# Cross-attention with layer norms, then a top-2 mixture-of-experts feed-forward layer

A Trainium2 kernel in raw Bass, and a series of changes to it. Each change is traced through the code, then its result is given.

The kernel walks over tiles of 128 tokens, and in slot t each engine works on different stages of neighbouring tiles: layer norm, Q/K/V projection, scores, softmax, output projection, second layer norm, and router logits. The Tensor engine writes eight PSUM banks that the stages share. `bank[4]` carries the attention output, the transposed rows, the logits and the rank sums, while `bank[7]` carries V, the output projection and later an expert result. The Scalar and Vector engines evacuate the banks, and normalised rows in `xr` are scattered to `xs` by expert. After the tile slots, a loop over blocks of 256 routed rows runs the expert MLPs and adds the results into `out`. Counting semaphores order the work, most of them raised once per finished item and awaited at a value computed from the slot or block number.

## The inputs

The reference program's inputs, by name, type and shape:

~~~text
x: float32 [64, 128, 256]
ctx_1024: float32 [64, 128, 256]
L0_xattn_W_q: float32 [256, 256]
L0_xattn_b_q: float32 [256]
L0_xattn_W_k: float32 [256, 256]
L0_xattn_b_k: float32 [256]
L0_xattn_W_v: float32 [256, 256]
L0_xattn_b_v: float32 [256]
L0_xattn_W_out: float32 [256, 256]
L0_xattn_b_out: float32 [256]
L0_ffn_W1: float32 [8, 256, 1024]
L0_ffn_b1: float32 [8, 1024]
L0_ffn_W2: float32 [8, 512, 256]
L0_ffn_b2: float32 [8, 256]
L0_ffn_Wr: float32 [256, 8]
L0_ffn_br: float32 [8]
~~~

## The kernel

This version passes the check below. Parts that the changes do not touch are left out, as marked.

~~~python
import math
from contextlib import ExitStack
import concourse.bass as bass
from concourse import mybir
F32 = mybir.dt.float32
F32R = mybir.dt.float32r
BF16 = mybir.dt.bfloat16
I32 = mybir.dt.int32
U32 = mybir.dt.uint32
ALU = mybir.AluOpType
ACT = mybir.ActivationFunctionType
AX_X = mybir.AxisListType.X
P = 128
D = 256
KC = D // P
H = 16
DH = D // H
E = 8
TOPK = 2
F = 512
FC = F // P
EPS = 1e-5
SCALE = DH ** -0.5
GB = 4
LB = 8
HC = 4
NCH = H // HC
ROW = 272
TOK, GATE = D, D + 1
EB = 2 * P
ET = EB // P
C_ID, C_TRI, C_ONE, C_I8, C_BASE, C_THR, C_BLK, C_T8, C_P, C_PAR, C_END = 0, 128, 256, 384, 392, 400, 464, 608, 672, 673, 675
C_BQ, C_BK, C_BV, C_WR, C_ALL = 675, 677, 679, 681, 700
DT = 32
LG, RK, CN = D, D + 32, D + 96
M = 16
def sizes(NB):
    T = NB * P
    REG = T + EB
    NBLK = (T * TOPK + E * (EB - 1)) // EB
    return T, REG, NBLK
def moe_layer(nc, x, ctxT, wqT, wkT, wvT, woT, bo, w1, b1, w2, b2, br, cst, out):
    NB = x.shape[0]
    T, REG, NT = sizes(NB)
    NI = NB // LB
    U = 4
    NTURN = -(-NT // U)
    NTH = T // EB
    HM = FC // 2
    EARLY = NB * 3 // 4
    assert NB % LB == 0 and NI >= 3 and M % U == 0 and EARLY % GB == 0
    assert (EARLY * P * TOPK - E * (EB - 1)) // EB >= M
    xs = nc.dram_tensor("routed_rows", (E * REG + EB, ROW), F32, kind="Internal").ap()
    def real(t):
        return 0 <= t < NB
    def count(t, per=1, done=None):
        return t * per + (per if done is None else done)
    def groups(t, per=1):
        return (t // GB + 1) * per
    def pairs(t, per=1):
        return (t // 2 + 1) * per
    def blk(i, u):
        return i * U + u
    def has(i, u):
        return not isinstance(i, int) or 0 <= i * U + u < NT
    def upto(i, u, per=1, done=None):
        return i * (U * per) + (u * per + (per if done is None else done))
    def upto2(i, u):
        return i * (U // 2 * 16) + (u // 2 + 1) * 16
    def turns(eng, slot, begun):
        for b in range(begun, M):
            slot(b // U, b % U)
        with eng.Fori(M // U, NTURN - 1) as i:
            for u in range(U):
                slot(i, u)
        for u in range(NT - U * (NTURN - 1)):
            slot(NTURN - 1, u)
    with ExitStack() as ctx:
        def sem(name):
            return ctx.enter_context(nc.semaphore(name))
        def sb(name, shape, dt):
            return ctx.enter_context(nc.sbuf_tensor(name, shape, dt))
        def overlaid(name, first, second):
            pair, need = [], 0
            for tiles in (first, second):
                with ExitStack() as part:
                    pair.append([part.enter_context(nc.sbuf_tensor(*tile)) for tile in tiles])
# ... lines 88 to 90 left out
        bank = [ctx.enter_context(nc.psum_tensor(f"bank{i}", [P, 512], F32)) for i in range(8)]
# ... lines 92 to 227 left out
        def _(sp):
            def load_x(t):
                if real(t - LB):
                    sp.wait_ge(s_xn, count(t - LB))
                sp.dma_start(x_in[:, t % LB, :], x[t]).then_inc(s_ldx[t % LB], 16)
            def load_c(g):
                if g >= 2:
                    sp.wait_ge(s_clo, KC * (g - 1))
                sp.dma_start(c_in[:, g % 2], ctxT[g]).then_inc(s_ldc[g % 2], 16)
            def before():
# ... lines 238 to 244 left out
                for dst, b in ((bob, bo), (brb, br)):
                    sp.dma_start(dst[:], b.rearrange("(o n) -> o n", o=1).to_broadcast([P, b.shape[0]])).then_inc(s_w, 16)
                for t in range(LB, LB + 6):
                    load_x(t)
                load_c(2)
            def slot(t):
                if real(t - 3):
                    sp.wait_ge(s_x2, count(t - 3))
                    sp.dma_start(out[(t - 3) * P:(t - 2) * P, :], x2[:, (t - 3) % 2, :]).then_inc(s_x2d[(t - 3) % 2], 16)
                if real(t - 1):
                    if real(t - 3):
                        sp.wait_ge(s_xb, count(t - 3))
                    sp.dma_start(xres[:, (t - 1) % 2, :], x[t - 1]).then_inc(s_ldr[(t - 1) % 2], 16)
                if real(t + 14):
                    load_x(t + 14)
                if t % GB == 0 and real(t + 3 * GB):
                    load_c(t // GB + 3)
                if real(t):
                    sp.wait_ge(s_mT, count(t))
                    for part in range(2):
                        sp.dma_start(nmr[part:part + 97:32, t % 2, :],
                                     nmT[H * part:H * (part + 1), t % 2, :]).then_inc(s_mrow[t % 2], 16)
# ... lines 267 to 280 left out
            def expert_slot(i, u):
                if has(i, u + 2):
                    if isinstance(i, int) and blk(i, u + 2) == M:
                        sp.wait_ge(s_tab, 2)
                        sp.wait_ge(s_sc, 16 * TOPK * NB)
                        sp.wait_ge(s_pd, 16 * E)
                    load_w1(i, u + 2)
                    load_rows(i, u + 2)
# ... lines 289 to 312 left out
            turns(sp, expert_slot, GB + 1)
        @block.tensor
        def _(pe):
            mm = nc.tensor.matmul
            def split3(dst, a_hi, a_lo, b_hi, b_lo):
                n = len(a_hi)
                for c in range(n):
                    mm(dst, a_hi[c], b_hi[c], start=(c == 0), stop=False)
                    mm(dst, a_hi[c], b_lo[c], start=False, stop=False)
                    last = mm(dst, a_lo[c], b_hi[c], start=False, stop=(c == n - 1))
                return last
            def to_T(t, bk):
                pe.wait_ge(s_xn, count(t))
                for c in range(KC):
                    last = nc.tensor.transpose(bk[:, c * P:(c + 1) * P], xn[:, t % LB, c * P:(c + 1) * P], ident)
                last.then_inc(s_xT, 1)
            def qk_proj(g, o, bk):
                par = g % 2
                if o == 0:
                    pe.wait_ge(s_xl, GB * (g + 1))
                if o == 2:
                    pe.wait_ge(s_clo, KC * (g + 1))
                w, c0, src = (0 if o < 2 else 1), (o % 2) * P, (0 if o < 2 else KC)
                split3(bk[:, :],
                       [w_hi[w][:, c, c0:c0 + P] for c in range(KC)], [w_lo[w][:, c, c0:c0 + P] for c in range(KC)],
                       [t_hi[:, par, src + c, :] for c in range(KC)], [t_lo[:, par, src + c, :] for c in range(KC)]
                       ).then_inc(s_qk, 1)
            def v_proj(t, bk):
                q, par = t % GB, (t // GB) % 2
                pe.wait_ge(s_clo, KC * (t // GB + 1))
                sl = slice(q * P, (q + 1) * P)
                split3(bk[:, 0:D],
                       [t_hi[:, par, KC + c, sl] for c in range(KC)], [t_lo[:, par, KC + c, sl] for c in range(KC)],
                       [w_hi[2][:, c, :] for c in range(KC)], [w_lo[2][:, c, :] for c in range(KC)]
                       ).then_inc(s_vm, 1)
            def scores(t):
# ... lines 349 to 354 left out
                for c in range(KC):
                    for b in range(NCH):
                        rows = slice(32 * b, 32 * (b + 1))
                        last = mm(bank[b][:, c * 2 * P:(c + 1) * 2 * P].rearrange("p (e n) -> p e n", e=2),
                                  q_T[c][rows, :], kT[rows, par, c, :, sl], start=True, stop=True)
                        if c == KC - 1:
                            last.then_inc(s_s, 1)
            def scores_T(t):
# ... lines 363 to 365 left out
                if real(t + 1):
                    pe.wait_ge(s_mx, count(t + 1, NCH))
                else:
                    pe.wait_ge(s_exp, count(t - 1, NCH))
                for b in range(NCH):
                    mm(bank[b][:, :], ones_bf[32 * b:32 * b + 2, :], nmr[32 * b:32 * b + 2, t % 2, :], start=True, stop=False)
                for r in range(HC):
                    c, e = r // 2, r % 2
                    for b in range(NCH):
                        rows = slice(32 * b, 32 * (b + 1))
                        last = mm(bank[b][:, r * P:(r + 1) * P], kT[rows, par, c, e, sl], q_T[c][rows, :],
                                  start=False, stop=(r == HC - 1))
                        if r == HC - 1:
                            last.then_inc(s_st, 1)
            def pv(t, b):
                pe.wait_ge(s_exp, count(t, NCH, b + 1))
                if b == 0:
                    pe.wait_ge(s_v, count(t))
                    if t == 0:
                        pe.wait_ge(s_bo, 1)
                    if real(t - 1):
                        pe.wait_ge(s_ct, count(t - 1))
                    if real(t - 3):
                        pe.wait_ge(s_lgt, count(t - 3))
                    if t % GB == 0 and real(t - 8):
                        pe.wait_ge(s_tp, groups(t - 8))
                    if t == EARLY + 4:
                        pe.wait_ge(s_cr, 1)
                for r in range(HC):
                    last = mm(bank[4][32 * r:32 * r + 32, b * P:(b + 1) * P], va[:, t % LB, HC * b + r, :],
                              pT[:, b, r * P:(r + 1) * P], start=True, stop=True)
                last.then_inc(s_pv, 1)
            def before():
                pe.wait_ge(s_const, 16)
                for q in range(GB):
                    to_T(q, bank[q])
                pe.wait_ge(s_wl, 2)
                for o in range(4):
                    qk_proj(0, o, bank[4 + o])
                for q in range(GB):
                    pe.wait_ge(s_xl, q + 1)
                    to_T(GB + q, bank[q])
                pe.wait_ge(s_wl, 4)
                for q in range(GB):
                    pe.wait_ge(s_ev, q + 1)
                    v_proj(q, bank[4 + q])
                pe.wait_ge(s_v, GB)
                pe.wait_ge(s_xl, LB)
            def squares_and_out(t):
                q = t % GB
                if real(t - 4):
                    pe.wait_ge(s_n2, count(t - 4))
                    pe.wait_ge(s_ct, min(t - 1, NB))
                    if not real(t - 2):
                        pe.wait_ge(s_lgt, count(t - 5))
                        if q == 2 and real(t - 10):
                            pe.wait_ge(s_tp, groups(t - 10))
                    for c in range(KC):
                        last = nc.tensor.transpose(bank[4][:, c * P:(c + 1) * P],
                                                   xr[:, (t - 4) % LB, c * P:(c + 1) * P], ident)
                    last.then_inc(s_t3, 1)
                if real(t - 3):
                    pe.wait_ge(s_cl, count(t - 3))
                    pe.wait_ge(s_v, min(t + 4, NB))
                    split3(bank[7][:, 0:D], [ch[:, c, :] for c in range(KC)], [cl[:, c, :] for c in range(KC)],
                           [w_hi[3][:, c, :] for c in range(KC)], [w_lo[3][:, c, :] for c in range(KC)]
                           ).then_inc(s_out, 1)
            def ranks_and_logits(t):
                q = t % GB
                if q == 1 and real(t - 9):
                    pe.wait_ge(s_carry, groups(t - 9, GB + 1))
                    pe.wait_ge(s_ct, min(t - 1, NB))
                    if real(t - 4):
                        pe.wait_ge(s_nT, count(t - 4))
                    if t - 9 in (EARLY - GB, NB - GB):
                        mm(bank[4][:, CN:CN + E], ones_bf[:], cm[:, GB, :], start=True, stop=True).then_inc(s_cnt, 1)
                    mm(bank[4][:, RK:RK + GB * E], tri_bf[:], mask[:].rearrange("p b e -> p (b e)"), start=True, stop=False)
                    mm(bank[4][:, RK:RK + GB * E], ones_bf[:], cm[:, 0:GB, :].rearrange("p b e -> p (b e)"),
                       start=False, stop=True).then_inc(s_rk, 1)
                if real(t - 4):
                    pe.wait_ge(s_nT, count(t - 4))
                    for c in range(KC):
                        last = mm(bank[4][:, LG:LG + E], nT[:, c, :], wrs[:, c, :], start=(c == 0), stop=(c == KC - 1))
                    last.then_inc(s_lg, 1)
            def keep_warm(n):
                for _ in range(n):
                    mm(bank[6][:, 0:D], w_hi[3][:, 0, 0:P], w_hi[3][:, 0, :], start=True, stop=True)
            def slot(t):
                q, g = t % GB, t // GB + 1
                if real(t):
                    scores(t)
                if t == 0:
                    to_T(LB, bank[6])
                    pe.wait_ge(s_bvr, 1)
                    for c in range(KC):
                        last = mm(bank[4][:, 0:D], ct[:, c].rearrange("p t m -> p (t m)"), w_in[:, 3, c, :],
                                  start=(c == 0), stop=(c == KC - 1))
                    last.then_inc(s_bvo, 1)
                    pe.wait_ge(s_set, 1)
                    pe.wait_ge(s_ones, 1)
                if real(GB * g):
                    if real(t - 1):
                        pe.wait_ge(s_mT, count(t - 1))
                    qk_proj(g, q, bank[5])
                squares_and_out(t)
                ranks_and_logits(t)
                if 60 <= t <= NB:
                    keep_warm(8)
                if real(t - 1):
                    scores_T(t - 1)
                if real(t + 4):
                    if real(t - 3):
                        pe.wait_ge(s_x2, count(t - 3))
                    else:
                        pe.wait_ge(s_v, t + 4)
                    v_proj(t + 4, bank[7])
                if real(t):
                    pe.wait_ge(s_nm, count(t))
                    pe.wait_ge(s_ev, min(GB + t + 1, NB))
                    nc.tensor.transpose(bank[5][0:2 * H, 0:P // 2].bitcast(BF16),
                                        nm[:].rearrange("p t h -> p (t h)"), id_bf[:]).then_inc(s_mt, 1)
                if 60 <= t <= NB:
                    keep_warm(5)
                if real(t - 1):
                    pv(t - 1, 0)
                    pv(t - 1, 1)
                if real(t + 9):
                    pe.wait_ge(s_xl, t + 9)
                    to_T(t + 9, bank[6])
                if real(t - 1):
                    pv(t - 1, 2)
                    pv(t - 1, 3)
            def rows_T(i, u):
# ... lines 499 to 501 left out
                for c in range(KC):
                    for t in range(ET):
                        last = nc.tensor.transpose(bank[5][:, c * EB + t * P:c * EB + (t + 1) * P],
                                                   xb[:, u % 2, t, c * P:(c + 1) * P], ident)
                last.then_inc(s_bT, 1)
            def up(i, u, bk, half, side):
                k = u % 2
                for m in range(HM):
                    at = side * F + (HM * half + m) * P
                    dst = bk[:, m * EB:(m + 1) * EB]
                    for c in range(KC):
                        mm(dst, w1h[k][:, c, at:at + P], xh[:, k, c, :], start=(c == 0), stop=False)
                        mm(dst, w1h[k][:, c, at:at + P], xl[:, k, c, :], start=False, stop=False)
                        last = mm(dst, w1l[k][:, c, at:at + P], xh[:, k, c, :], start=False, stop=(c == KC - 1))
                return last
            def down(i, u, e):
                pe.wait_ge(s_al, upto(i, u, 2))
                for t in range(ET):
                    if has(i, u - 1):
                        pe.wait_ge(s_yg, upto(i, u - 1, ET, t + 1))
                    dst = bank[6 + t][:, 0:D]
                    for c in range(FC):
                        h, l = (a[:, u % 2, c, t * P:(t + 1) * P] for a in (ah, al))
                        at = e * (FC * D) + c * D
                        mm(dst, h, w2h[:, bass.ds(at, D)], start=(c == 0), stop=False)
                        mm(dst, h, w2l[:, bass.ds(at, D)], start=False, stop=False)
                        last = mm(dst, l, w2h[:, bass.ds(at, D)], start=False, stop=(c == FC - 1))
                    last.then_inc(s_y, 1)
            def expert(i, u):
                return pe.value_load(tab[0:1, 0, bass.ds(blk(i, u), 1)], min_val=0, max_val=E - 1)
# ... lines 532 to 541 left out
            def expert_slot(i, u, between=None):
                up_half(i, u, 0)
                if has(i, u + 1):
                    rows_T(i, u + 1)
                if between is not None:
                    ranks_and_logits(between)
                up_half(i, u, 1)
                if has(i, u - 1):
                    if isinstance(i, int) and blk(i, u) == 1:
                        pe.wait_ge(s_w2l, E // 2)
                        pe.wait_ge(s_w2lp, E)
                        pe.wait_ge(s_x2, NB)
                    down(i, u - 1, expert(i, u - 1))
            def last(i, u):
                down(i, u - 1, expert(i, u - 1))
            before()
            for t in range(NB + 1):
                slot(t)
                if t == 56:
                    pe.wait_ge(s_b1l, 16)
                    pe.wait_ge(s_xl, NB)
                    nc.tensor.transpose(bank[6][:, 0:E * 2 * FC], b1r[:], ident[0:E * 2 * FC, 0:E * 2 * FC]).then_inc(s_b1t, 1)
                if t == NB - 1:
                    pe.wait_ge(s_mT, NB)
                    rows_T(0, 0)
            for k in range(GB + 1):
                if k == 0:
                    keep_warm(8)
                squares_and_out(NB + 1 + k)
                expert_slot(k // U, k % U, NB + 1 + k)
            turns(pe, expert_slot, GB + 1)
            last(NTURN - 1, NT - U * (NTURN - 1))
        @block.scalar
        def _(act):
            def xT_hi(t, bk):
                q, par = t % GB, (t // GB) % 2
                act.wait_ge(s_xT, count(t))
                if q == 0 and real(t - LB):
                    act.wait_ge(s_qk, GB * (t // GB - 1))
                nc.scalar.activation(t_hi[:, par, 0:KC, q * P:(q + 1) * P],
                                     bk[:, 0:D].rearrange("p (c n) -> p c n", c=KC), ACT.Copy).then_inc(s_xh, 1)
            def ctx_hi(g, c):
                act.wait_ge(s_ldc[g % 2], (g // 2 + 1) * 16)
                act.wait_ge(s_vm, GB * (g - 1))
                nc.scalar.activation(t_hi[:, g % 2, KC + c, :], c_in[:, g % 2, c, :], ACT.Copy).then_inc(s_chi, 1)
            def qk_out(g, o, bk):
                par, c = g % 2, o % 2
                act.wait_ge(s_qk, GB * g + o + 1)
                if o == 0 and g >= 3:
                    act.wait_ge(s_st, GB * (g - 2) * NCH)
                if o > 0 and g >= 2:
                    act.wait_ge(s_st, GB * (g - 1) * NCH)
                if o < 2:
                    dst = qT0[:, g % 3, :] if o == 0 else qT1[:, g % 2, :]
                    nc.scalar.activation(dst, bk[:, :], ACT.Identity, bias=bqc[:, c:c + 1]).then_inc(s_ev, 1)
                else:
                    for e in range(2):
                        last = nc.scalar.activation(kT[:, par, c, e, :], bk[:, :], ACT.Identity,
                                                    bias=bke[:, c, e:e + 1], scale=consts[:, C_PAR + e:C_PAR + e + 1])
                    last.then_inc(s_ev, 1)
            def v_rows(t, bk):
# ... lines 603 to 605 left out
                nc.scalar.activation(va[:, t % LB, :, 0:DH], bk[:, 0:D].rearrange("p (h d) -> p h d", h=H),
                                     ACT.Copy).then_inc(s_v, 1)
            def ln1_norm(t):
                k, h = (t // 2) % 2, t % 2
                act.wait_ge(s_rs1, pairs(t))
                if real(t - LB):
                    act.wait_ge(s_xT, count(t - LB))
                nc.scalar.activation(xn[:, t % LB, :], x_in[:, t % LB, :], ACT.Identity,
                                     bias=nb1[:, k, h:h + 1], scale=rs1[:, k, h:h + 1]).then_inc(s_xn, 1)
            def exps(t, b):
                act.wait_ge(s_st, count(t, NCH, b + 1))
                if real(t - 1):
                    act.wait_ge(s_pv, count(t - 1, NCH, b + 1))
                nc.scalar.activation(pT[:, b, :], bank[b][:, :], ACT.Exp, scale=SCALE).then_inc(s_exp, 1)
            def w_part_hi(n):
                act.wait_ge(s_wn[n], 16)
                nc.scalar.activation(w_hi[n], w_in[:, n], ACT.Copy).then_inc(s_wh, 1)
            def before():
                for n, w in enumerate((wqT, wkT, wvT, woT)):
# ... lines 625 to 632 left out
                    xT_hi(q, bank[q])
                w_part_hi(2)
                ln1_norm(4)
                ln1_norm(5)
                w_part_hi(3)
                ln1_norm(6)
                ln1_norm(7)
                act.wait_ge(s_bke, 1)
                for o in range(4):
                    qk_out(0, o, bank[4 + o])
                for q in range(GB):
                    xT_hi(GB + q, bank[q])
                act.wait_ge(s_ones, 1)
                for q in range(GB):
                    v_rows(q, bank[4 + q])
                ln1_norm(LB)
                xT_hi(LB, bank[6])
                ln1_norm(LB + 1)
                act.wait_ge(s_chi, 2 * KC)
            def rows(t):
                act.wait_ge(s_rs2, count(t - 4))
                if real(t - 4 - LB):
                    act.wait_ge(s_free, count(t - 4 - LB))
                nc.scalar.activation(xr[:, (t - 4) % LB, 0:D], x2[:, t % 2, :], ACT.Identity,
                                     bias=nb2[:, t % 2:t % 2 + 1], scale=rs2[:, t % 2:t % 2 + 1]).then_inc(s_n2, 1)
            def slot(t):
                q, g = t % GB, t // GB + 1
                if real(t - 4) and t != NB + 2:
                    rows(t)
                if real(t - 4):
                    act.wait_ge(s_t3, count(t - 4))
                    if real(t - 5):
                        act.wait_ge(s_lg, count(t - 5))
                    nc.scalar.activation(nT[:].rearrange("p c n -> p (c n)"), bank[4][:, 0:D], ACT.Copy).then_inc(s_nT, 1)
                if real(GB * g):
                    qk_out(g, q, bank[5])
                if q == 0 and real(t - 8):
                    act.wait_ge(s_gd, groups(t - 8))
                    nc.scalar.activation(ge[:], gd[:], ACT.Exp).then_inc(s_ge, 1)
                if 60 <= t < 64:
                    w2_hi(2 * (t - 60))
                    w2_hi(2 * (t - 60) + 1)
                if t == NB - 1:
                    w1_hi(0, 0)
                if t == NB:
                    x_hi(0, 0)
                if real(t - 1):
                    for b in range(NCH):
                        exps(t - 1, b)
                if real(t):
                    act.wait_ge(s_mt, count(t))
                    if real(t - 2):
                        act.wait_ge(s_mrow[t % 2], pairs(t - 2, 32))
                    nc.scalar.activation(nmT[:, t % 2, :], bank[5][0:2 * H, 0:P // 2].bitcast(BF16),
                                         ACT.Copy).then_inc(s_mT, 1)
                if real(t - 2):
                    act.wait_ge(s_cT, count(t - 2))
                    if real(t - 3):
                        act.wait_ge(s_out, count(t - 3))
                    nc.scalar.activation(ch[:], cT[:], ACT.Copy).then_inc(s_ch, 1)
                if real(t + 4):
                    v_rows(t + 4, bank[7])
                if real(t + 9):
                    xT_hi(t + 9, bank[6])
                if q % 2 == 0 and real(GB * (g + 1)):
                    ctx_hi(g + 1, q // 2)
                if real(t + 10):
                    ln1_norm(t + 10)
            def w2_hi(e):
                act.wait_ge(s_w2[e], 16)
                if e == 0:
                    act.wait_ge(s_vm, NB)
                sl = slice(e * FC * D, (e + 1) * FC * D)
                nc.scalar.activation(w2h[:, sl], w2l[:, sl].bitcast(F32), ACT.Copy).then_inc(s_w2h, 1)
            def w1_hi(i, u):
                if has(i, u - 2):
                    act.wait_ge(s_g, upto(i, u - 2, 2))
                for c in range(KC):
                    act.wait_ge(s_w1[u % 2][c], upto2(i, u))
                    nc.scalar.activation(w1h[u % 2][:, c, :], w1r[u % 2][:, c, :], ACT.Copy).then_inc(s_w1h, 1)
            def x_hi(i, u):
                act.wait_ge(s_bT, upto(i, u))
                if has(i, u - 2):
                    act.wait_ge(s_g, upto(i, u - 2, 2))
                nc.scalar.activation(xh[:, u % 2].rearrange("p c n -> p (c n)"), bank[5][:, :], ACT.Copy).then_inc(s_bh, 1)
            def silu(i, u, half):
                act.wait_ge(s_a, upto(i, u, 2, half + 1))
                act.wait_ge(s_meta, upto(i, u))
                for m in range(HM):
                    c = HM * half + m
                    if has(i, u - 1):
                        act.wait_ge(s_ac, upto(i, u - 1, FC, c + 1))
                    nc.scalar.activation(sa[:, c, :], bank[2 * half][:, m * EB:(m + 1) * EB], ACT.Silu,
                                         bias=b1c[:, u % 2, c:c + 1]).then_inc(s_sa, 1)
            def gated_bias(i, u):
                if isinstance(i, int) and blk(i, u) == 0:
                    act.wait_ge(s_b2, 16)
                act.wait_ge(s_meta, upto(i, u))
# ... lines 731 to 733 left out
                for t in range(ET):
                    nc.scalar.activation(b2g[:, u % 2, t, :], b2r[:, bass.ds(e * D, D)], ACT.Copy,
                                         scale=gt[:, u % U, t:t + 1]).then_inc(s_bg, 1)
            def act_hi(i, u, half):
# ... lines 738 to 740 left out
                sl = slice(HM * half, HM * (half + 1))
                nc.scalar.activation(ah[:, u % 2, sl, :], ac[:, sl, :], ACT.Copy).then_inc(s_ah, 1)
            def first_slot():
                silu(0, 0, 0)
                w1_hi(0, 1)
                silu(0, 0, 1)
                x_hi(0, 1)
                rows(NB + 2)
                act_hi(0, 0, 0)
                gated_bias(0, 0)
                act_hi(0, 0, 1)
            def expert_slot(i, u):
                if has(i, u + 1):
                    w1_hi(i, u + 1)
                silu(i, u, 0)
                act_hi(i, u, 0)
                gated_bias(i, u)
                silu(i, u, 1)
                if has(i, u + 1):
                    x_hi(i, u + 1)
                act_hi(i, u, 1)
# ... lines 762 to 769 left out
            def idle_rows(experts):
                for e in experts:
                    r = act.value_load(prow[0:1, e:e + 1], min_val=0, max_val=E * REG - EB)
                    act.dma_start(xs[bass.ds(r, EB), :].rearrange("(t p) c -> p t c", p=P), pad).then_inc(s_pd, 16)
# ... lines 774 to 790 left out
        def _(dve):
            V = nc.vector
# ... lines 793 to 804 left out
            def xT_lo(t, bk):
                q, par = t % GB, (t // GB) % 2
                dve.wait_ge(s_xh, count(t))
                V.tensor_tensor(t_lo[:, par, 0:KC, q * P:(q + 1) * P], bk[:, 0:D].rearrange("p (c n) -> p c n", c=KC),
                                t_hi[:, par, 0:KC, q * P:(q + 1) * P].bitcast(F32), ALU.subtract).then_inc(s_xl, 1)
            def maxima(t, b):
                dve.wait_ge(s_s, count(t, NCH, b + 1))
                V.tensor_reduce(mx[:, t % 2, HC * b:HC * (b + 1)], bank[b][:, :].rearrange("p (h k) -> p h k", h=HC),
                                AX_X, ALU.max).then_inc(s_mx, 1)
            def top2(t):
                n, b0 = groups(t), t % LB
                dve.wait_ge(s_lgt, count(t + GB - 1))
                for q in range(GB):
                    V.max(mx8[:, q, :], lg[:, b0 + q, :]).then_inc(s_top, 1)
# ... lines 819 to 822 left out
            def onehots(t):
                n = groups(t)
                dve.wait_ge(s_ix, n * GB)
                V.tensor_copy(ixf[:], ix8[:, :, 0:TOPK]).then_inc(s_ixf, 1)
# ... lines 827 to 834 left out
            def carry(t, q):
                if q == 0:
                    dve.wait_ge(s_mask, groups(t))
                    V.tensor_copy(cm[:, 0, :], cm[:, GB, :]).then_inc(s_carry, 1)
                dve.wait_ge(s_carry, groups(t, GB + 1) - (GB - q))
                V.tensor_tensor(cm[:, q + 1, :], cm[:, q, :], mask[:, q, :], ALU.add).then_inc(s_carry, 1)
            def gates(t, step):
# ... lines 842 to 856 left out
            def ranks(t):
                dve.wait_ge(s_rk, groups(t))
                V.tensor_tensor(tpos[:], bank[4][:, RK:RK + GB * E].rearrange("p (b e) -> p b e", b=GB),
                                consts[:, C_BASE:C_BASE + E].rearrange("p (o e) -> p o e", o=1).to_broadcast([P, GB, E]),
                                ALU.add).then_inc(s_tp, 1)
            def dests(t):
                n = groups(t)
                dve.wait_ge(s_tp, n)
                for k in range(TOPK):
                    V.tensor_tensor(dsel[:, :, k, :], oh[:, :, k, :], tpos[:], ALU.mult).then_inc(s_dsel, 1)
            def dest_sums(t):
                n = groups(t)
                dve.wait_ge(s_dsel, TOPK * n)
                V.tensor_reduce(dstf[:], dsel[:], AX_X, ALU.add).then_inc(s_dstf, 1)
            def row_ends(t):
# ... lines 872 to 878 left out
                V.tensor_tensor(xr[:, b0:b0 + GB, GATE:GATE + E], gg[:, :, 0, :], gg[:, :, 1, :], ALU.add)
                V.tensor_copy(xr[:, b0:b0 + GB, TOK].bitcast(I32), tokf[:, b0:b0 + GB]).then_inc(s_route, 1)
                V.tensor_scalar(tokf[:, b0:b0 + GB], tokf[:, b0:b0 + GB], float(LB * P), None, ALU.add)
            def w_part_lo(n):
                dve.wait_ge(s_wh, n + 1)
                V.tensor_tensor(w_lo[n], w_in[:, n], w_hi[n].bitcast(F32), ALU.subtract).then_inc(s_wl, 1)
# ... lines 885 to 917 left out
            def logits_out(t):
                dve.wait_ge(s_lg, count(t))
                V.tensor_tensor(lg[:, t % LB, :], bank[4][:, LG:LG + E], brb[:], ALU.add).then_inc(s_lgt, 1)
            def read_counts(n):
                dve.wait_ge(s_cnt, n)
                V.tensor_copy(cnt[:], bank[4][:, CN:CN + E]).then_inc(s_cr, 1)
# ... lines 924 to 931 left out
            def last_sums(t):
                u = t - 3
                if real(t - 2):
                    dve.wait_ge(s_pv, count(t - 2, NCH))
                    V.transpose(ct[:].rearrange("p b t m -> p (b t m)"), bank[4][:, :]).then_inc(s_ct, 1)
                    dve.wait_ge(s_ct, count(t - 2))
                    V.reciprocal(rs[:], ct[:, :, :, DH]).then_inc(s_rs, 1)
                if t == NB + 1:
                    choices(NB - 8)
                if real(u):
                    dve.wait_ge(s_out, count(u))
                    dve.wait_ge(s_xb, count(u))
                    dve.wait_ge(s_n2, count(u - 2))
                    dve.wait_ge(s_x2d[u % 2], pairs(u - 2, 16))
                    V.tensor_tensor(x2[:, u % 2, :], bank[7][:, 0:D], xrb[:, u % 2, :], ALU.add).then_inc(s_x2, 1)
                if real(t - 2):
                    dve.wait_ge(s_rs, count(t - 2))
# ... lines 949 to 953 left out
                if real(u):
                    dve.wait_ge(s_x2, count(u))
                    V.bn_stats(st2[:], x2[:, u % 2, :]).then_inc(s_st2, 1)
                if real(t - 2):
# ... lines 958 to 983 left out
            def slot(t):
                q = t % GB
                if real(t - 2):
                    dve.wait_ge(s_pv, count(t - 2, NCH))
                    V.transpose(ct[:].rearrange("p b t m -> p (b t m)"), bank[4][:, :]).then_inc(s_ct, 1)
                if real(t):
                    for b in range(NCH):
# ... lines 991 to 995 left out
                if real(t - 2):
                    dve.wait_ge(s_ct, count(t - 2))
                    V.reciprocal(rs[:], ct[:, :, :, DH]).then_inc(s_rs, 1)
                if real(t):
# ... lines 1000 to 1009 left out
                if real(u):
                    dve.wait_ge(s_out, count(u))
                    dve.wait_ge(s_xb, count(u))
                    if real(u - 2):
                        dve.wait_ge(s_n2, count(u - 2))
                        dve.wait_ge(s_x2d[u % 2], pairs(u - 2, 16))
                    V.tensor_tensor(x2[:, u % 2, :], bank[7][:, 0:D], xrb[:, u % 2, :], ALU.add).then_inc(s_x2, 1)
                if real(t - 2):
                    dve.wait_ge(s_rs, count(t - 2))
# ... lines 1019 to 1023 left out
                if real(u):
                    dve.wait_ge(s_x2, count(u))
                    V.bn_stats(st2[:], x2[:, u % 2, :]).then_inc(s_st2, 1)
                if real(t - 2):
# ... lines 1028 to 1065 left out
            def w1_lo(i, u):
                for c in range(KC):
                    dve.wait_ge(s_w1h, upto(i, u, KC, c + 1))
                    V.tensor_tensor(w1l[u % 2][:, c, :], w1r[u % 2][:, c, :], w1h[u % 2][:, c, :].bitcast(F32),
                                    ALU.subtract).then_inc(s_w1l, 1)
# ... lines 1071 to 1079 left out
            def x_lo(i, u):
                dve.wait_ge(s_bh, upto(i, u))
                V.tensor_tensor(xl[:, u % 2].rearrange("p c n -> p (c n)"), bank[5][:, :],
                                xh[:, u % 2].rearrange("p c n -> p (c n)").bitcast(F32), ALU.subtract).then_inc(s_bl, 1)
# ... lines 1084 to 1107 left out
            def step(ins):
                steps[0] += 1
                ins.then_inc(s_t, 1)
                dve.wait_ge(s_t, steps[0])
            def over_blocks(ap, n):
                return ap.rearrange("p (o e) -> p o e", o=1).to_broadcast([1, n, E])
            def thresholds(op):
# ... lines 1115 to 1117 left out
                return scr
            def sums_upto(dst, src):
                scr = scratch[:, 0:E * E].rearrange("p (e k) -> p e k", e=E)
                step(V.tensor_tensor(scr, consts[:, C_T8:C_T8 + E * E].rearrange("p (e k) -> p e k", e=E),
# ... lines 1122 to 1139 left out
            def early_blocks():
                step(V.tensor_reduce(full[:], thresholds(ALU.is_le), AX_X, ALU.add))
                step(V.tensor_scalar(full[:], full[:], -1.0, None, ALU.add))
                sums_upto(incl[:], full[:])
# ... lines 1144 to 1150 left out
            def early_owners():
                step(V.tensor_scalar(skip[:], part[:, 0:E], -float(EB), float(REG), ALU.mult, ALU.add))
                owners(M)
            def early_starts():
                starts(M, 0, False)
                dve.sem_inc(s_tab, 1)
# ... lines 1157 to 1167 left out
            def late_owners():
                owners(NT - M)
            def late_starts():
                starts(NT - M, M, True)
                dve.sem_inc(s_tab, 1)
# ... lines 1173 to 1187 left out
            def expert_slot(i, u, between=None):
                if has(i, u + 1):
                    w1_lo(i, u + 1)
                mult(i, u, 0)
                if has(i, u + 1):
                    meta(i, u + 1)
                if between is not None:
                    last_routing(between)
                act_lo(i, u, 0)
                mult(i, u, 1)
                if has(i, u + 1):
                    x_lo(i, u + 1)
                act_lo(i, u, 1)
                if has(i, u - 1):
                    gate(i, u - 1)
# ... lines 1203 to 1240 left out
        def _(pool):
            G = nc.gpsimd
# ... lines 1243 to 1253 left out
            def ctx_lo(g, c):
                pool.wait_ge(s_chi, KC * g + c + 1)
                G.tensor_tensor(t_lo[:, g % 2, KC + c, :], c_in[:, g % 2, c, :], t_hi[:, g % 2, KC + c, :].bitcast(F32),
                                ALU.subtract).then_inc(s_clo, 1)
            def free_rows(t):
                pool.wait_ge(s_sc, count(t, 16 * TOPK))
                pool.sem_inc(s_free, 1)
            def scatter(t):
                for k in range(TOPK):
                    G.indirect_dma_start(out=xs[:, :],
                                         out_offset=bass.IndirectOffsetOnAxis(
                                             ap=dsti[:, (t // GB) % 2, t % GB, k:k + 1], axis=0),
                                         in_=xr[:, t % LB, :], in_offset=None).then_inc(s_sc, 16)
            def ctx_first(g):
                pool.wait_ge(s_ldc[g % 2], 16)
# ... lines 1269 to 1286 left out
            def slot(t):
                q, g = t % GB, t // GB + 1
                if real(t - 2):
                    u = t - 2
                    pool.wait_ge(s_ldr[u % 2], pairs(u, 16))
                    if real(u - 2):
                        pool.wait_ge(s_x2, count(u - 2))
                    G.tensor_tensor(xrb[:, u % 2, :], xres[:, u % 2, :], bob[:], ALU.add).then_inc(s_xb, 1)
                if q % 2 == 1 and real(GB * (g + 1)):
                    ctx_lo(g + 1, q // 2)
                if real(t - 11):
                    free_rows(t - 11)
                if real(t - 10):
                    pool.wait_ge(s_route, groups(t - 10))
                    scatter(t - 10)
                if real(t - 3):
                    u, k = t - 3, (t - 3) % 2
                    if real(u - 2):
                        pool.wait_ge(s_n2, count(u - 2))
                    rstd(s_ve2, s_pr2, s_rs2, count(u), ve2[:], mv2[:, k, 0:1], 1, nm2[:, k:k + 1],
                         rs2[:, k:k + 1], nb2[:, k:k + 1])
                if real(t - 2):
                    pool.wait_ge(s_ch, count(t - 2))
                    if real(t - 3):
                        pool.wait_ge(s_out, count(t - 3))
                    G.tensor_tensor(cl[:], cT[:], ch[:].bitcast(F32), ALU.subtract).then_inc(s_cl, 1)
                if t % 2 == 1 and real(t + 11):
                    rstd1(t + 11)
            def expert_slot(i, u):
                for t in range(ET):
                    pool.wait_ge(s_yg, upto(i, u, ET, t + 1))
                    if t == 0 and has(i, u - 1):
                        pool.wait_ge(s_add, upto(i, u - 1, 16 * ET))
                    pool.sem_inc(s_turn, 1)
                    nc.gpsimd.indirect_dma_start(out=out[:, :],
                                                 out_offset=bass.IndirectOffsetOnAxis(ap=tk[:, u % U, t:t + 1], axis=0),
                                                 in_=yg[:, u % 2, t, :], in_offset=None, compute_op=ALU.add).then_inc(s_add, 16)
# ... lines 1324 to 1349 left out
_INS = ["x", "ctx_1024", "L0_xattn_W_q", "L0_xattn_W_k", "L0_xattn_W_v", "L0_xattn_W_out", "L0_xattn_b_out",
        "L0_ffn_W1", "L0_ffn_b1", "L0_ffn_W2", "L0_ffn_b2", "L0_ffn_br"]
_TRANSPOSED = ("L0_xattn_W_q", "L0_xattn_W_k", "L0_xattn_W_v", "L0_xattn_W_out")
def shape_constants(NB):
    import numpy as np
    T, REG, NBLK = sizes(NB)
# ... lines 1356 to 1370 left out
def kernel(**inputs):
# ... lines 1372 to 1376 left out
    NB = inputs["x"].shape[0]
# ... lines 1378 to 1389 left out
    for name, a in laid.items():
        arrays[f"in_{name}"] = a
        args.append(nc.dram_tensor(f"in_{name}", a.shape, mybir.dt.from_np(a.dtype), kind="ExternalInput").ap())
    args.append(nc.dram_tensor("out_rows", (NB * P + EB, D), F32, kind="ExternalOutput").ap())
# ... lines 1394 to 1397 left out
~~~

## The check

Each version is built for the chip and then run in the instruction-level simulator with its race detector on. The run must end, and the outputs must be finite and agree with the reference within bounds. A version can fail by a data race (a PSUM bank conflict among them), a semaphore race, a deadlock, NaN or inf, wrong values, a read of memory that it has not written, or a refusal by the build. The simulator fills memory that was never written with NaN and refuses most reads of bytes that still belong to an earlier tile.

## Change 1, to the kernel above

~~~diff
--- before.py
+++ after.py
@@ -411,21 +411,21 @@
                     v_proj(q, bank[4 + q])
                 pe.wait_ge(s_v, GB)
                 pe.wait_ge(s_xl, LB)
-            def squares_and_out(t):
-                q = t % GB
+            def squares(t):
                 if real(t - 4):
                     pe.wait_ge(s_n2, count(t - 4))
-                    pe.wait_ge(s_ct, min(t - 1, NB))
-                    if not real(t - 2):
-                        pe.wait_ge(s_lgt, count(t - 5))
-                        if q == 2 and real(t - 10):
-                            pe.wait_ge(s_tp, groups(t - 10))
+                    pe.wait_ge(s_v, min(t + 4, NB))
+                    if not real(t + 3):
+                        pe.wait_ge(s_x2, count(t - 4))
                     for c in range(KC):
-                        last = nc.tensor.transpose(bank[4][:, c * P:(c + 1) * P],
+                        last = nc.tensor.transpose(bank[7][:, D + c * P:D + (c + 1) * P],
                                                    xr[:, (t - 4) % LB, c * P:(c + 1) * P], ident)
                     last.then_inc(s_t3, 1)
+            def out_proj(t):
                 if real(t - 3):
                     pe.wait_ge(s_cl, count(t - 3))
+                    if real(t - 4):
+                        pe.wait_ge(s_nT, count(t - 4))
                     pe.wait_ge(s_v, min(t + 4, NB))
                     split3(bank[7][:, 0:D], [ch[:, c, :] for c in range(KC)], [cl[:, c, :] for c in range(KC)],
                            [w_hi[3][:, c, :] for c in range(KC)], [w_lo[3][:, c, :] for c in range(KC)]
@@ -444,6 +444,11 @@
                        start=False, stop=True).then_inc(s_rk, 1)
                 if real(t - 4):
                     pe.wait_ge(s_nT, count(t - 4))
+                    pe.wait_ge(s_ct, min(t - 1, NB))
+                    if not real(t - 2):
+                        pe.wait_ge(s_lgt, count(t - 5))
+                        if q == 2 and real(t - 10):
+                            pe.wait_ge(s_tp, groups(t - 10))
                     for c in range(KC):
                         last = mm(bank[4][:, LG:LG + E], nT[:, c, :], wrs[:, c, :], start=(c == 0), stop=(c == KC - 1))
                     last.then_inc(s_lg, 1)
@@ -463,11 +468,12 @@
                     last.then_inc(s_bvo, 1)
                     pe.wait_ge(s_set, 1)
                     pe.wait_ge(s_ones, 1)
+                squares(t)
                 if real(GB * g):
                     if real(t - 1):
                         pe.wait_ge(s_mT, count(t - 1))
                     qk_proj(g, q, bank[5])
-                squares_and_out(t)
+                out_proj(t)
                 ranks_and_logits(t)
                 if 60 <= t <= NB:
                     keep_warm(8)
@@ -567,7 +573,8 @@
             for k in range(GB + 1):
                 if k == 0:
                     keep_warm(8)
-                squares_and_out(NB + 1 + k)
+                squares(NB + 1 + k)
+                out_proj(NB + 1 + k)
                 expert_slot(k // U, k % U, NB + 1 + k)
             turns(pe, expert_slot, GB + 1)
             last(NTURN - 1, NT - U * (NTURN - 1))
@@ -657,13 +664,13 @@
                                      bias=nb2[:, t % 2:t % 2 + 1], scale=rs2[:, t % 2:t % 2 + 1]).then_inc(s_n2, 1)
             def slot(t):
                 q, g = t % GB, t // GB + 1
-                if real(t - 4) and t != NB + 2:
+                if real(t - 4) and t > NB and t != NB + 2:
                     rows(t)
                 if real(t - 4):
                     act.wait_ge(s_t3, count(t - 4))
                     if real(t - 5):
                         act.wait_ge(s_lg, count(t - 5))
-                    nc.scalar.activation(nT[:].rearrange("p c n -> p (c n)"), bank[4][:, 0:D], ACT.Copy).then_inc(s_nT, 1)
+                    nc.scalar.activation(nT[:].rearrange("p c n -> p (c n)"), bank[7][:, D:2 * D], ACT.Copy).then_inc(s_nT, 1)
                 if real(GB * g):
                     qk_out(g, q, bank[5])
                 if q == 0 and real(t - 8):
@@ -696,6 +703,8 @@
                     xT_hi(t + 9, bank[6])
                 if q % 2 == 0 and real(GB * (g + 1)):
                     ctx_hi(g + 1, q // 2)
+                if t < NB and real(t - 3):
+                    rows(t + 1)
                 if real(t + 10):
                     ln1_norm(t + 10)
             def w2_hi(e):
~~~

The change splits `squares_and_out` into `squares` and `out_proj`, moves the transposes and the `nT` read to the upper half of `bank[7]`, and issues most `rows` calls one slot earlier. Two things are to be checked: whether every `squares` write to `bank[7]`, the last slots included, is ordered against other engines' reads of that bank, and whether `out_proj`'s wait on `s_nT` can always be met.

For t up to `NB`, `squares(t)` writes columns 256 to 511 of `bank[7]` behind `pe.wait_ge(s_v, min(t + 4, NB))`, which covers the Scalar read of V for tile t+3. The Vector read of tile t-4's projection is covered by the `s_x2` wait before `v_proj` in slot t-1, or by `count(t - 4)` here.

In the last slots expert blocks come between. At `k = 1`, `expert_slot` ends with `down` for block 0, which writes `bank[6]` and `bank[7][:, 0:D]`; the Vector engine's `gate` consumes them. At `k = 2`, `squares(NB + 3)` waits for `NB` on `s_n2`, `s_v` and `s_x2`. All three count attention tiles and need nothing from `down`. `s_yg`, which `down` itself awaits before rewriting `bank[6 + t]`, is missing. The transposes can therefore meet the pending Vector read, and the Trainium skill's PSUM page counts disjoint columns of one bank as a collision.

`out_proj(t)` awaits `s_nT` at t-3. That copy needs `s_t3` at t-3 from `squares(t)`, already issued, and `s_lg` at t-4 from slot t-1. This wait is met; the `bank[7]` pair is a data race.

Verdict: it fails with a data race.

Result: the version failed with a data race.

~~~text
PsumBankConflict: PSUM bank conflict (core 0): DVE READ(bank7) and the earlier PE WRITE(bank7) both use PSUM bank 7, partitions 0-31, and nothing orders them: the earlier instruction is PE instruction #4653 and engine DVE is only synchronized with PE instructions through #4651. Two engines may not access one 2048-byte PSUM bank within the same 32-partition quadrant at the same time, reads included and whether or not their bytes overlap (here partitions 0-127 on PE and 0-127 on DVE): the bank is one single-ported RAM per partition and the hardware does not arbitrate. On trn2 the NEFF runs to completion and NRT reports TRAINIUM_NC_ERROR_TYPE_PSUM_COLLISION (NRT_EXEC_COMPLETED_WITH_ERR, code 1004), a colliding read can return corrupted data and a colliding Activation or DVE write is mostly dropped; measured for every pairing of a PE write, an Activation read or write and a DVE read or write in one block, clean across quadrants and across banks. Order the two with a semaphore wait, or put them on different banks. (neuron-cc's scheduler fences such pairs, in a pass concourse does not run; Tile serializes the accesses to each PSUM bank.)
[cut]
~~~

## Change 2, to the kernel above

~~~diff
--- before.py
+++ after.py
@@ -696,6 +696,8 @@
                     xT_hi(t + 9, bank[6])
                 if q % 2 == 0 and real(GB * (g + 1)):
                     ctx_hi(g + 1, q // 2)
+                if t < NB and real(t - 3):
+                    rows(t + 1)
                 if real(t + 10):
                     ln1_norm(t + 10)
             def w2_hi(e):
~~~

The change adds a call `rows(t + 1)` near the end of the Scalar engine's `slot(t)`, for slots from 3 to `NB - 1`, and leaves the existing `rows(t)` call in place. Two things are to be checked: whether each value of `s_n2` that a wait names implies that tile's row in `xr` is final, and whether `x2[:, t % 2, :]` still holds the intended tile at every `rows` call.

In slot 3 the new line calls `rows(4)`: tile 0 goes to `xr[:, 0, 0:D]` and `s_n2` becomes 1. Slot 4 opens with the kept `rows(t)`, which is `rows(4)` again: the same bytes, and `s_n2` becomes 2. Its only wait is `act.wait_ge(s_rs2, count(t - 4))`, value 1, already met by the first call, since `real(t - 4 - LB)` is false. Between the two stands only `ln1_norm(13)`, which waits on `s_rs1` and `s_xT`. No wait on `s_n2` separates two writes of one buffer, and issue order on the queue does not show that the first write has finished. They race.

The count is a second fault. The Tensor engine's slot 5 takes `s_n2` at 2 for tile 1, whose row is written only at the end of Scalar slot 4. It is met later, because the value 2 itself comes from the racing write.

`x2[:, 0, :]` is next filled with tile 2. That add needs `s_out` at 3, hence `s_ch` at 3, whose copy Scalar issues in slot 4 behind the second `rows(4)`. Both calls see tile 0.

Verdict: it fails with a data race.

Result: the version failed with a data race.

~~~text
RaceCondition: Single-core race (core 0)
WRITE(rows) without proper synchronization with prior op WRITE(rows) which is Activation instruction #75, but this WRITE is only synchronized with Activation instructions through #68.
Prior Instruction I-10946 : ACT Activation wait:S[ln2_rstd_done]>=1 out=[dt.float32@rows_set:[[2176, 128], [1, 256]]] in=[dt.float32@x2_set:[[512, 128], [1, 256]], dt.float32@ln2_shift_set:[[2, 128], [1, 1]], dt.float32@ln2_rstd_set:[[2, 128], [1, 1]], 0] func=ActivationFunctionType.Identity  update:S[ln2_done]++1
[cut]
~~~

## Change 3, to the kernel above

~~~diff
--- before.py
+++ after.py
@@ -411,19 +411,16 @@
                     v_proj(q, bank[4 + q])
                 pe.wait_ge(s_v, GB)
                 pe.wait_ge(s_xl, LB)
-            def squares_and_out(t):
-                q = t % GB
+            def squares(t):
                 if real(t - 4):
                     pe.wait_ge(s_n2, count(t - 4))
-                    pe.wait_ge(s_ct, min(t - 1, NB))
-                    if not real(t - 2):
-                        pe.wait_ge(s_lgt, count(t - 5))
-                        if q == 2 and real(t - 10):
-                            pe.wait_ge(s_tp, groups(t - 10))
+                    if real(t - 5):
+                        pe.wait_ge(s_nT, count(t - 5))
                     for c in range(KC):
-                        last = nc.tensor.transpose(bank[4][:, c * P:(c + 1) * P],
+                        last = nc.tensor.transpose(bank[7][:, D + c * P:D + (c + 1) * P],
                                                    xr[:, (t - 4) % LB, c * P:(c + 1) * P], ident)
                     last.then_inc(s_t3, 1)
+            def out_proj(t):
                 if real(t - 3):
                     pe.wait_ge(s_cl, count(t - 3))
                     pe.wait_ge(s_v, min(t + 4, NB))
@@ -444,6 +441,11 @@
                        start=False, stop=True).then_inc(s_rk, 1)
                 if real(t - 4):
                     pe.wait_ge(s_nT, count(t - 4))
+                    pe.wait_ge(s_ct, min(t - 1, NB))
+                    if not real(t - 2):
+                        pe.wait_ge(s_lgt, count(t - 5))
+                        if q == 2 and real(t - 10):
+                            pe.wait_ge(s_tp, groups(t - 10))
                     for c in range(KC):
                         last = mm(bank[4][:, LG:LG + E], nT[:, c, :], wrs[:, c, :], start=(c == 0), stop=(c == KC - 1))
                     last.then_inc(s_lg, 1)
@@ -463,11 +465,12 @@
                     last.then_inc(s_bvo, 1)
                     pe.wait_ge(s_set, 1)
                     pe.wait_ge(s_ones, 1)
+                squares(t)
                 if real(GB * g):
                     if real(t - 1):
                         pe.wait_ge(s_mT, count(t - 1))
                     qk_proj(g, q, bank[5])
-                squares_and_out(t)
+                out_proj(t)
                 ranks_and_logits(t)
                 if 60 <= t <= NB:
                     keep_warm(8)
@@ -567,7 +570,8 @@
             for k in range(GB + 1):
                 if k == 0:
                     keep_warm(8)
-                squares_and_out(NB + 1 + k)
+                squares(NB + 1 + k)
+                out_proj(NB + 1 + k)
                 expert_slot(k // U, k % U, NB + 1 + k)
             turns(pe, expert_slot, GB + 1)
             last(NTURN - 1, NT - U * (NTURN - 1))
@@ -657,13 +661,13 @@
                                      bias=nb2[:, t % 2:t % 2 + 1], scale=rs2[:, t % 2:t % 2 + 1]).then_inc(s_n2, 1)
             def slot(t):
                 q, g = t % GB, t // GB + 1
-                if real(t - 4) and t != NB + 2:
+                if real(t - 4) and t > NB and t != NB + 2:
                     rows(t)
                 if real(t - 4):
                     act.wait_ge(s_t3, count(t - 4))
                     if real(t - 5):
                         act.wait_ge(s_lg, count(t - 5))
-                    nc.scalar.activation(nT[:].rearrange("p c n -> p (c n)"), bank[4][:, 0:D], ACT.Copy).then_inc(s_nT, 1)
+                    nc.scalar.activation(nT[:].rearrange("p c n -> p (c n)"), bank[7][:, D:2 * D], ACT.Copy).then_inc(s_nT, 1)
                 if real(GB * g):
                     qk_out(g, q, bank[5])
                 if q == 0 and real(t - 8):
@@ -696,6 +700,8 @@
                     xT_hi(t + 9, bank[6])
                 if q % 2 == 0 and real(GB * (g + 1)):
                     ctx_hi(g + 1, q // 2)
+                if t < NB and real(t - 3):
+                    rows(t + 1)
                 if real(t + 10):
                     ln1_norm(t + 10)
             def w2_hi(e):
~~~

The change separates `squares` from `out_proj`, puts the transposes in the upper half of `bank[7]` behind waits on `s_n2` and `s_nT`, and issues most `rows` calls a slot earlier. Two things are to be checked: whether Tensor engine writes to either half of `bank[7]` are ordered against other engines' reads of that bank, and whether `s_n2` rises once per tile in an order that lets every engine proceed.

In slot 4, `squares(4)` writes columns 256 to 511 of `bank[7]` and raises `s_t3` to 1. The Scalar copy into `nT` waits for that value alone, since `real(t - 5)` is false, and reads `bank[7][:, D:2 * D]`. Behind the transposes the Tensor engine issues `qk_proj` and `out_proj(4)`, which writes `bank[7][:, 0:D]` after `s_cl` at 2 and `s_v` at 8. Those values rest on `ch` of tile 1 and `v_rows(7, bank[7])`, both in Scalar slot 3, before the copy. The first Tensor wait on `s_nT` at 1 stands in `ranks_and_logits(4)`, after `out_proj(4)`. Write and read of one bank are unordered, though their columns differ.

A second fault lies in the last slots: `squares(NB + 3)` writes `bank[7]` after `down` of block 0 without awaiting `s_yg`. Slot 4 comes first.

For `s_n2`, slots 3 to `NB - 1` issue `rows(4)` to `rows(NB)`, `slot` keeps NB+1 and NB+3, and `first_slot` has `rows(NB + 2)`: one per tile. `rows(t + 1)` rests on `out_proj(t)`, which does not wait for it. That place holds; the bank access is a data race.

Verdict: it fails with a data race.

Result: the version failed with a data race.

~~~text
PsumBankConflict: PSUM bank conflict (core 0): Activation READ(bank7) and the earlier PE WRITE(bank7) both use PSUM bank 7, partitions 0-31, and nothing orders them: the earlier instruction is PE instruction #296 and engine Activation is only synchronized with PE instructions through #284. Two engines may not access one 2048-byte PSUM bank within the same 32-partition quadrant at the same time, reads included and whether or not their bytes overlap (here partitions 0-127 on PE and 0-127 on Activation): the bank is one single-ported RAM per partition and the hardware does not arbitrate. On trn2 the NEFF runs to completion and NRT reports TRAINIUM_NC_ERROR_TYPE_PSUM_COLLISION (NRT_EXEC_COMPLETED_WITH_ERR, code 1004), a colliding read can return corrupted data and a colliding Activation or DVE write is mostly dropped; measured for every pairing of a PE write, an Activation read or write and a DVE read or write in one block, clean across quadrants and across banks. Order the two with a semaphore wait, or put them on different banks. (neuron-cc's scheduler fences such pairs, in a pass concourse does not run; Tile serializes the accesses to each PSUM bank.)
[cut]
~~~

## Change 4, to the kernel above

~~~diff
--- before.py
+++ after.py
@@ -411,7 +411,7 @@
                     v_proj(q, bank[4 + q])
                 pe.wait_ge(s_v, GB)
                 pe.wait_ge(s_xl, LB)
-            def squares_and_out(t):
+            def squares(t):
                 q = t % GB
                 if real(t - 4):
                     pe.wait_ge(s_n2, count(t - 4))
@@ -424,6 +424,7 @@
                         last = nc.tensor.transpose(bank[4][:, c * P:(c + 1) * P],
                                                    xr[:, (t - 4) % LB, c * P:(c + 1) * P], ident)
                     last.then_inc(s_t3, 1)
+            def out_proj(t):
                 if real(t - 3):
                     pe.wait_ge(s_cl, count(t - 3))
                     pe.wait_ge(s_v, min(t + 4, NB))
@@ -463,11 +464,12 @@
                     last.then_inc(s_bvo, 1)
                     pe.wait_ge(s_set, 1)
                     pe.wait_ge(s_ones, 1)
+                squares(t)
                 if real(GB * g):
                     if real(t - 1):
                         pe.wait_ge(s_mT, count(t - 1))
                     qk_proj(g, q, bank[5])
-                squares_and_out(t)
+                out_proj(t)
                 ranks_and_logits(t)
                 if 60 <= t <= NB:
                     keep_warm(8)
@@ -567,7 +569,8 @@
             for k in range(GB + 1):
                 if k == 0:
                     keep_warm(8)
-                squares_and_out(NB + 1 + k)
+                squares(NB + 1 + k)
+                out_proj(NB + 1 + k)
                 expert_slot(k // U, k % U, NB + 1 + k)
             turns(pe, expert_slot, GB + 1)
             last(NTURN - 1, NT - U * (NTURN - 1))
~~~

The change splits `squares_and_out` into `squares` and `out_proj` and issues `squares` before `qk_proj` in each Tensor engine slot, with its waits and `bank[4]` target kept. Two things are to be checked: whether `s_n2` and `s_ct` reach their awaited values without needing Tensor engine work that now follows `squares`, and whether `bank[4]` is free of pending reads when the transposes are written.

`squares(t)` awaits `s_n2` at t-3, raised by `rows(t)` at the head of Scalar slot t. That call needs `s_rs2` at t-3, which rests on `out_proj(t - 1)`. The `qk_proj` that now follows `squares(t)` raises `s_qk`, awaited in `qk_out` and `xT_hi`. `qk_out` of slot t stands behind `rows(t)`. `xT_hi(t + 8)` in Scalar slot t-1 asks, at t divisible by 4, for t+4: four from `before` plus one from each of slots 0 to t-1. `s_ct` at t-1 comes from the transpose that opens Vector slot t, after `s_pv` at 4(t-1), which `pv(t - 2, 3)` gave at the end of Tensor slot t-1. No circle closes.

In `bank[4]`, the `pv(t - 2, ...)` result is read before `s_ct` reaches t-1. The logits of tile t-5 were read before `pv(t - 2, 0)` passed its `s_lgt` wait at t-4. The Scalar copy of tile t-5 was awaited through `s_nT` in `ranks_and_logits(t - 1)`. Rank sums are covered by the `s_tp` wait in `pv`, and past `NB + 1` the explicit waits take over. `qk_proj` itself writes `bank[5]`, so the transposes meet no pending read.

Verdict: it passes the check.

Result: the version passed the check.

## Change 5, to the kernel above

~~~diff
--- before.py
+++ after.py
@@ -663,7 +663,7 @@
                     act.wait_ge(s_t3, count(t - 4))
                     if real(t - 5):
                         act.wait_ge(s_lg, count(t - 5))
-                    nc.scalar.activation(nT[:].rearrange("p c n -> p (c n)"), bank[4][:, 0:D], ACT.Copy).then_inc(s_nT, 1)
+                    nc.scalar.activation(nT[:].rearrange("p c n -> p (c n)"), bank[7][:, D:2 * D], ACT.Copy).then_inc(s_nT, 1)
                 if real(GB * g):
                     qk_out(g, q, bank[5])
                 if q == 0 and real(t - 8):
~~~

The change makes the Scalar engine's copy into `nT` read `bank[7][:, D:2 * D]` in place of `bank[4][:, 0:D]`. Two things are to be checked: whether the transposes counted by `s_t3` have written the columns that this copy reads, and whether the read of `bank[7]` is ordered against the writes of `v_proj` and the output projection to that bank.

`s_t3` is raised behind transposes into `bank[4][:, c * P:(c + 1) * P]`, columns 0 to 255 of `bank[4]`. The copy now reads columns 256 to 511 of `bank[7]`. `v_proj` and the output projection write only `0:D` there; the upper half was last filled in `before` by `qk_proj(0, 3, bank[7])`, so `nT` would receive an old K projection. That is one fault, but it would show only when outputs are compared.

For the order on `bank[7]`, take slot 4. After the transposes raise `s_t3` to 1, `squares_and_out(4)` goes straight on to write `bank[7][:, 0:D]`, waiting for `s_cl` at 2 and `s_v` at 8. These rest on `ch` of tile 1 and on `v_rows(7, bank[7])`, both in Scalar slot 3. The copy in Scalar slot 4 waits for `s_t3` at 1 only. The Tensor engine first awaits `s_nT` in `ranks_and_logits(4)`, after the projection was issued, so `v_proj` is ordered and the projection is not. The Trainium skill's PSUM page makes a Tensor write against a Scalar read of one bank a collision even at other columns. The copy races at once.

Verdict: it fails with a data race.

Result: the version failed with a data race.

~~~text
PsumBankConflict: PSUM bank conflict (core 0): Activation READ(bank7) and the earlier PE WRITE(bank7) both use PSUM bank 7, partitions 0-31, and nothing orders them: the earlier instruction is PE instruction #296 and engine Activation is only synchronized with PE instructions through #290. Two engines may not access one 2048-byte PSUM bank within the same 32-partition quadrant at the same time, reads included and whether or not their bytes overlap (here partitions 0-127 on PE and 0-127 on Activation): the bank is one single-ported RAM per partition and the hardware does not arbitrate. On trn2 the NEFF runs to completion and NRT reports TRAINIUM_NC_ERROR_TYPE_PSUM_COLLISION (NRT_EXEC_COMPLETED_WITH_ERR, code 1004), a colliding read can return corrupted data and a colliding Activation or DVE write is mostly dropped; measured for every pairing of a PE write, an Activation read or write and a DVE read or write in one block, clean across quadrants and across banks. Order the two with a semaphore wait, or put them on different banks. (neuron-cc's scheduler fences such pairs, in a pass concourse does not run; Tile serializes the accesses to each PSUM bank.)
[cut]
~~~

## Change 6, on top of change 4

~~~diff
--- before.py
+++ after.py
@@ -412,21 +412,20 @@
                 pe.wait_ge(s_v, GB)
                 pe.wait_ge(s_xl, LB)
             def squares(t):
-                q = t % GB
                 if real(t - 4):
                     pe.wait_ge(s_n2, count(t - 4))
-                    pe.wait_ge(s_ct, min(t - 1, NB))
-                    if not real(t - 2):
-                        pe.wait_ge(s_lgt, count(t - 5))
-                        if q == 2 and real(t - 10):
-                            pe.wait_ge(s_tp, groups(t - 10))
+                    pe.wait_ge(s_v, min(t + 4, NB))
+                    if not real(t - 1):
+                        pe.wait_ge(s_x2, min(t - 3, NB))
                     for c in range(KC):
-                        last = nc.tensor.transpose(bank[4][:, c * P:(c + 1) * P],
+                        last = nc.tensor.transpose(bank[7][:, D + c * P:D + (c + 1) * P],
                                                    xr[:, (t - 4) % LB, c * P:(c + 1) * P], ident)
                     last.then_inc(s_t3, 1)
             def out_proj(t):
                 if real(t - 3):
                     pe.wait_ge(s_cl, count(t - 3))
+                    if real(t - 4):
+                        pe.wait_ge(s_nT, count(t - 4))
                     pe.wait_ge(s_v, min(t + 4, NB))
                     split3(bank[7][:, 0:D], [ch[:, c, :] for c in range(KC)], [cl[:, c, :] for c in range(KC)],
                            [w_hi[3][:, c, :] for c in range(KC)], [w_lo[3][:, c, :] for c in range(KC)]
@@ -699,6 +698,8 @@
                     xT_hi(t + 9, bank[6])
                 if q % 2 == 0 and real(GB * (g + 1)):
                     ctx_hi(g + 1, q // 2)
+                if t < NB and real(t - 3):
+                    rows(t + 1)
                 if real(t + 10):
                     ln1_norm(t + 10)
             def w2_hi(e):
~~~

The change moves the `squares` transposes to the upper half of `bank[7]` with new waits on `s_v` and `s_x2`, adds an `s_nT` wait to `out_proj`, and adds a `rows(t + 1)` call to the Scalar engine's `slot`. Two things are to be checked: whether the copy into `nT` reads the columns that `squares` writes, and whether `s_n2` counts each tile's finished row exactly once.

`squares(t)` now writes `bank[7][:, D + c * P:D + (c + 1) * P]`, columns 256 to 511. The Scalar copy into `nT` is not in the diff and still reads `bank[4][:, 0:D]`, where `pv` leaves attention output. So the copy takes the wrong data. In Scalar `slot(4)`, however, that copy stands behind the opening `rows(t)`, and an earlier fault is met there.

For `s_n2`, the new line in slot 3 calls `rows(4)`, which writes tile 0 to `xr[:, 0, 0:D]` and raises the count to 1. The kept line `if real(t - 4) and t != NB + 2:` is true at t = 4, so slot 4 calls `rows(4)` again on the same bytes and raises it to 2. The second call waits for `s_rs2` at 1, which the first already needed, and skips `s_free` because tile -8 is not real. Only `ln1_norm(13)` lies between, awaiting `s_rs1` and `s_xT`. Nothing on the Scalar queue waits for the first write to finish before the second. Two unsynchronised writes of `xr` are a data race, and every tile but the last three is counted twice.

Verdict: it fails with a data race.

Result: the version failed with a data race.

~~~text
RaceCondition: Single-core race (core 0)
WRITE(rows) without proper synchronization with prior op WRITE(rows) which is Activation instruction #75, but this WRITE is only synchronized with Activation instructions through #68.
Prior Instruction I-11009 : ACT Activation wait:S[ln2_rstd_done]>=1 out=[dt.float32@rows_set:[[2176, 128], [1, 256]]] in=[dt.float32@x2_set:[[512, 128], [1, 256]], dt.float32@ln2_shift_set:[[2, 128], [1, 1]], dt.float32@ln2_rstd_set:[[2, 128], [1, 1]], 0] func=ActivationFunctionType.Identity  update:S[ln2_done]++1
[cut]
~~~

## Change 7, on top of change 4

~~~diff
--- before.py
+++ after.py
@@ -411,22 +411,30 @@
                     v_proj(q, bank[4 + q])
                 pe.wait_ge(s_v, GB)
                 pe.wait_ge(s_xl, LB)
-            def squares(t):
-                q = t % GB
+            def squares(t, dst):
+                for c in range(KC):
+                    last = nc.tensor.transpose(dst[:, c * P:(c + 1) * P], xr[:, (t - 4) % LB, c * P:(c + 1) * P], ident)
+                last.then_inc(s_t3, 1)
+            def squares_ahead(t):
                 if real(t - 4):
                     pe.wait_ge(s_n2, count(t - 4))
-                    pe.wait_ge(s_ct, min(t - 1, NB))
-                    if not real(t - 2):
-                        pe.wait_ge(s_lgt, count(t - 5))
-                        if q == 2 and real(t - 10):
-                            pe.wait_ge(s_tp, groups(t - 10))
-                    for c in range(KC):
-                        last = nc.tensor.transpose(bank[4][:, c * P:(c + 1) * P],
-                                                   xr[:, (t - 4) % LB, c * P:(c + 1) * P], ident)
-                    last.then_inc(s_t3, 1)
+                    pe.wait_ge(s_v, min(t + 4, NB))
+                    if not real(t + 3):
+                        pe.wait_ge(s_x2, count(t - 4))
+                    squares(t, bank[7][:, D:2 * D])
+            def last_squares(t):
+                if real(t - 4):
+                    pe.wait_ge(s_n2, count(t - 4))
+                    pe.wait_ge(s_ct, NB)
+                    pe.wait_ge(s_lgt, count(t - 5))
+                    if t % GB == 2 and real(t - 10):
+                        pe.wait_ge(s_tp, groups(t - 10))
+                    squares(t, bank[4][:, 0:D])
             def out_proj(t):
                 if real(t - 3):
                     pe.wait_ge(s_cl, count(t - 3))
+                    if real(t - 4) and t <= NB:
+                        pe.wait_ge(s_nT, count(t - 4))
                     pe.wait_ge(s_v, min(t + 4, NB))
                     split3(bank[7][:, 0:D], [ch[:, c, :] for c in range(KC)], [cl[:, c, :] for c in range(KC)],
                            [w_hi[3][:, c, :] for c in range(KC)], [w_lo[3][:, c, :] for c in range(KC)]
@@ -445,6 +453,7 @@
                        start=False, stop=True).then_inc(s_rk, 1)
                 if real(t - 4):
                     pe.wait_ge(s_nT, count(t - 4))
+                    pe.wait_ge(s_ct, min(t - 1, NB))
                     for c in range(KC):
                         last = mm(bank[4][:, LG:LG + E], nT[:, c, :], wrs[:, c, :], start=(c == 0), stop=(c == KC - 1))
                     last.then_inc(s_lg, 1)
@@ -464,7 +473,7 @@
                     last.then_inc(s_bvo, 1)
                     pe.wait_ge(s_set, 1)
                     pe.wait_ge(s_ones, 1)
-                squares(t)
+                squares_ahead(t)
                 if real(GB * g):
                     if real(t - 1):
                         pe.wait_ge(s_mT, count(t - 1))
@@ -569,7 +578,7 @@
             for k in range(GB + 1):
                 if k == 0:
                     keep_warm(8)
-                squares(NB + 1 + k)
+                last_squares(NB + 1 + k)
                 out_proj(NB + 1 + k)
                 expert_slot(k // U, k % U, NB + 1 + k)
             turns(pe, expert_slot, GB + 1)
@@ -660,7 +669,7 @@
                                      bias=nb2[:, t % 2:t % 2 + 1], scale=rs2[:, t % 2:t % 2 + 1]).then_inc(s_n2, 1)
             def slot(t):
                 q, g = t % GB, t // GB + 1
-                if real(t - 4) and t != NB + 2:
+                if real(t - 4) and t > NB and t != NB + 2:
                     rows(t)
                 if real(t - 4):
                     act.wait_ge(s_t3, count(t - 4))
@@ -699,6 +708,8 @@
                     xT_hi(t + 9, bank[6])
                 if q % 2 == 0 and real(GB * (g + 1)):
                     ctx_hi(g + 1, q // 2)
+                if t < NB and real(t - 3):
+                    rows(t + 1)
                 if real(t + 10):
                     ln1_norm(t + 10)
             def w2_hi(e):
~~~

The change sends the main loop's transposes to the upper half of `bank[7]` through `squares_ahead`, keeps later ones in `bank[4]` through `last_squares`, and issues most `rows` calls a slot earlier. Two things are to be checked: whether the logits matmul and `last_squares` write `bank[4]` only after its pending reads, and whether the copy into `nT` reads, in every slot, the bank that holds that tile's transposes.

The logits matmul in slot t comes after `s_nT` at t-3 and the added `s_ct` at `min(t - 1, NB)`, so the Vector transpose of tile t-2 has read `bank[4]`. The logits of tile t-5 were read before `pv(t - 2, 0)` passed its `s_lgt` wait. `last_squares` awaits `s_ct` at `NB`, `s_lgt` at t-4 and, where `t % GB == 2`, `s_tp`. Those writes are ordered.

The copy into `nT` is outside the diff and reads `bank[4][:, 0:D]` in every slot. At t = 4, `squares_ahead(4)` writes `bank[7]` and raises `s_t3` to 1 after `s_n2` at 1 and `s_v` at 8, both given by Scalar slot 3. The version it starts from had `s_ct` at 3 before that increment; here the Tensor engine first awaits that value later, in `ranks_and_logits`. So the copy, held by `s_t3` alone, can run while Vector slot 4 transposes `bank[4][:, :]` for tile 2 after `s_pv` at 12. The Trainium skill's PSUM page counts two reads of one bank by different engines as a collision. The copy also takes attention output, since tile 0's transposes lie in `bank[7]`; the clash comes with the read itself, before any value is compared.

Verdict: it fails with a data race.

Result: the version failed with a data race.

~~~text
PsumBankConflict: PSUM bank conflict (core 0): Activation READ(bank4) and the earlier DVE READ(bank4) both use PSUM bank 4, partitions 0-31, and nothing orders them: the earlier instruction is DVE instruction #115 and engine Activation is only synchronized with DVE instructions through #109. Two engines may not access one 2048-byte PSUM bank within the same 32-partition quadrant at the same time, reads included and whether or not their bytes overlap (here partitions 0-127 on DVE and 0-127 on Activation): the bank is one single-ported RAM per partition and the hardware does not arbitrate. On trn2 the NEFF runs to completion and NRT reports TRAINIUM_NC_ERROR_TYPE_PSUM_COLLISION (NRT_EXEC_COMPLETED_WITH_ERR, code 1004), a colliding read can return corrupted data and a colliding Activation or DVE write is mostly dropped; measured for every pairing of a PE write, an Activation read or write and a DVE read or write in one block, clean across quadrants and across banks. Order the two with a semaphore wait, or put them on different banks. (neuron-cc's scheduler fences such pairs, in a pass concourse does not run; Tile serializes the accesses to each PSUM bank.)
[cut]
~~~
